# A change to a kernel

A Trainium2 kernel in raw Bass. Each change is traced through the code before it is run; then its result is given, and at the end why.

## The inputs

From the reference program:

~~~python
kernel_name = 'mk_decoder_preln_d2_seqx_r4_c01aa3'
~~~

The reference program's inputs, by name, type and shape:

~~~text
x: float32 [4, 1024, 256]
ctx_1024: float32 [4, 77, 256]
L0_attn_W_in: float32 [256, 1024]
L0_attn_conv_w: float32 [512, 4]
L0_attn_conv_b: float32 [512]
L0_attn_W_xproj: float32 [512, 48]
L0_attn_W_dt: float32 [16, 512]
L0_attn_b_dt: float32 [512]
L0_attn_A_log: float32 [512, 16]
L0_attn_D: float32 [512]
L0_attn_W_out: float32 [512, 256]
L0_ffn_router_w: float32 [256, 8]
L0_ffn_router_b: float32 [8]
L0_ffn_expert_w: float32 [8, 256, 256]
L0_ffn_expert_b: float32 [8, 256]
L1_attn_wq: float32 [256, 256]
L1_attn_wk: float32 [256, 256]
L1_attn_wv: float32 [256, 256]
L1_attn_wo: float32 [256, 256]
L1_xattn_Wq: float32 [256, 256]
L1_xattn_bq: float32 [256]
L1_xattn_Wk: float32 [256, 256]
L1_xattn_bk: float32 [256]
L1_xattn_Wv: float32 [256, 256]
L1_xattn_bv: float32 [256]
L1_xattn_Wo: float32 [256, 256]
L1_xattn_bo: float32 [256]
L1_ffn_wg: float32 [8, 256]
L1_ffn_bg: float32 [8]
L1_ffn_Wgate: float32 [8, 1024, 256]
L1_ffn_Wup: float32 [8, 1024, 256]
L1_ffn_Wdown: float32 [8, 256, 1024]
~~~

## The kernel

This version passes the check below. Parts that the changes do not touch are left out, as marked.

~~~python
from contextlib import ExitStack
import concourse.bass as bass
from concourse import mybir
import numpy as np
F32 = mybir.dt.float32
F32R = mybir.dt.float32r
BF16 = mybir.dt.bfloat16
I32 = mybir.dt.int32
U32 = mybir.dt.uint32
ALU = mybir.AluOpType
ACT = mybir.ActivationFunctionType
AX = mybir.AxisListType
P = 128
NB, SEQ, D = 4, 1024, 256
TOK = NB * SEQ
NT = TOK // P
KD = D // P
CH = 512
TC = CH // P
NCH = TOK // CH
# ... lines 21 to 32 left out
def after(eng, sem, i, per, k=None):
    eng.wait_ge(sem, i * per + (per if k is None else k))
def free(eng, sem, i, per, back=2):
    if not isinstance(i, int) or i >= back:
        eng.wait_ge(sem, (i - back + 1) * per)
def n_positive(n):
    return not isinstance(n, int) or n > 0
# ... lines 40 to 43 left out
        self.ident = self.sb(ctx, "ident", [P, P])
# ... lines 45 to 51 left out
    def sb(self, ctx, name, shape, dt=F32):
        return ctx.enter_context(self.nc.sbuf_tensor(name, shape, dt))
    def ps(self, ctx, name, shape, dt=F32):
        return ctx.enter_context(self.nc.psum_tensor(name, shape, dt))
    def sem(self, ctx, name):
        self.in_use.append(self.nc.alloc_semaphore(name=name))
        return self.in_use[-1]
# ... lines 59 to 63 left out
    def __init__(self, K, ctx, tag, heads_apart=False):
        nc = K.nc
        self.K, self.nc, self.heads_apart = K, nc, heads_apart
        sb = lambda n, s, d=F32: K.sb(ctx, f"{tag}_{n}", s, d)
# ... lines 68 to 74 left out
        sem = lambda n: K.sem(ctx, f"{tag}_{n}")
# ... lines 76 to 111 left out
    def scalar(self, eng, i, p, s_used=None, per_used=None):
# ... lines 113 to 119 left out
def load_and_constants(K):
    nc, io = K.nc, K.io
    with ExitStack() as c:
        s_x, s_c = K.sem(c, "ld_x"), K.sem(c, "ld_c")
# ... lines 124 to 136 left out
        def _(eng):
            eng.wait_ge(s_c, 1)
            nc.gpsimd.affine_select(out=K.ident[:, :], in_=K.ident[:, :], compare_op=ALU.not_equal, fill=1.0,
                                    base=0, pattern=[[-1, P]], channel_multiplier=1)
            nc.gpsimd.iota(K.iota8[:, :], pattern=[[1, 8]], base=0, channel_multiplier=0,
                           allow_small_or_imprecise_dtypes=True)
# ... lines 143 to 155 left out
def mamba(K):
    nc, io, R = K.nc, K.io, K.resid
    DI = io["mb_D"].shape[0]
    ME = DI // P
# ... lines 160 to 164 left out
    PAIRS = NST // 2
# ... lines 166 to 168 left out
    LAST = NCH - 1
    assert ME == TC == 4 and CPB == 2 and NCH > 2 and TAPS <= CH
    START = [("LN0", 0), ("LN1", 0), ("XC1", 0), ("XC2", 0), ("XC0", 0), ("XC3", 0), ("LN0", 1), ("LN1", 1),
# ... lines 172 to 183 left out
    with ExitStack() as c:
        sb = lambda n, s, d=F32: K.sb(c, f"mb_{n}", s, d)
        sem = lambda n: K.sem(c, f"mb_s_{n}")
# ... lines 187 to 215 left out
        s_w, s_in, s_x1, s_x2, s_a, s_set, s_diag, s_stats, s_mv, s_veps, s_rstd, s_xn = (
# ... lines 217 to 222 left out
        s_c = [sem(f"c{j}") for j in range(PAIRS)]
# ... lines 224 to 226 left out
        PLACE = {("LN0", 0): 6, ("LN1", 0): 0, ("XC1", 0): 1, ("XC2", 0): 2, ("XC0", 0): 3, ("XC3", 0): 4, ("LN0", 1): 5,
# ... lines 228 to 233 left out
        def bank_free(eng, name, ch):
            if (name, ch) not in START:
                eng.wait_ge(s_read, use(name, ch) - 1)
            else:
                before = [n for n in START[:START.index((name, ch))] if PLACE[n] == PLACE[name, ch]]
# ... lines 239 to 282 left out
        def step_sizes(eng, unit, ch, m):
            nth = ch * ME + m
# ... lines 285 to 295 left out
        def _(eng):
# ... lines 297 to 303 left out
            def moments(ch):
# ... lines 305 to 320 left out
            def scans(G):
# ... lines 322 to 324 left out
                if ch % 2 == 0:
                    eng.wait_ge(s_dec, 2 * G + 2)
                    both = lambda T: T[r][:, :, :].rearrange("p k t -> p (k t)")
# ... lines 328 to 424 left out
        def _(eng):
# ... lines 426 to 493 left out
            def rounded(ch, m):
                nth = ch * ME + m
# ... lines 496 to 501 left out
            def logarithm(ch, m):
                nth = ch * ME + m
# ... lines 504 to 617 left out
            def transpose(ch, k):
                if k == 0:
                    eng.wait_ge(s_xn, (ch + 1) * TC)
                bank_free(eng, f"LN{k}", ch)
                for t in range(TC):
                    last = nc.tensor.transpose(psum(f"LN{k}", ch)[:, t * P:(t + 1) * P], xn[:, t, k * P:(k + 1) * P], K.ident[:, :])
                last.then_inc(s_A, 1)
# ... lines 625 to 747 left out
        self.eng, self.sem, self.i, self.size, self.n = eng, sem, i, size, 0
# ... lines 749 to 759 left out
def _context_and_route(K, table):
    nc, io, R = K.nc, K.io, K.resid
    NE = io["t1_w"].shape[0]
    RB = 4
# ... lines 764 to 772 left out
    with ExitStack() as c:
        sb = lambda n, s, d=F32: K.sb(c, f"cr_{n}", s, d)
        sem = lambda n: K.sem(c, f"cr_{n}")
# ... lines 776 to 778 left out
        ones, before = sb("ones", [P, P]), sb("before", [P, P])
# ... lines 780 to 800 left out
        s_in, s_set, s_A, s_read, s_h, s_gelu, s_g, s_o, s_res, s_shift = (
# ... lines 802 to 807 left out
        s_out = [sem(f"out{q}") for q in range(RB)]
# ... lines 809 to 948 left out
        def _(eng):
# ... lines 950 to 964 left out
            def scatter(ch):
# ... lines 966 to 968 left out
                for t in range(TC):
                    nc.gpsimd.indirect_dma_start(K.h1_sorted, bass.IndirectOffsetOnAxis(ap=slot[q][:, t:t + 1], axis=0),
                                                 rows_[q][:, t, :], None).then_inc(s_out[q], 16)
# ... lines 972 to 978 left out
            nc.gpsimd.affine_select(out=before[:, :], in_=before[:, :], compare_op=ALU.is_ge, fill=0.0, base=-1,
                                    pattern=[[1, P]], channel_multiplier=-1).then_inc(s_set, 1)
# ... lines 981 to 988 left out
            for q in range(RB):
                eng.wait_ge(s_out[q], NCH // RB * 16 * TC)
        @block.scalar
        def _(eng):
# ... lines 993 to 997 left out
            def normalise(ch):
                q = ch % RB
                eng.wait_ge(s_shift, ch + 1)
                if ch >= RB:
                    eng.wait_ge(s_out[q], ch // RB * 16 * TC)
# ... lines 1003 to 1039 left out
        def _(eng):
# ... lines 1041 to 1086 left out
            eng.wait_ge(s_in, ALL_IN)
# ... lines 1088 to 1105 left out
def _expert_units(K, table):
    nc, io = K.nc, K.io
    NE = io["t1_w"].shape[0]
    BUFS = 4
    with ExitStack() as c:
        sb = lambda n, s, d=F32: K.sb(c, f"eu_{n}", s, d)
        sem = lambda n: K.sem(c, f"eu_{n}")
# ... lines 1113 to 1118 left out
        to = [sb(f"to{q}", [P, 2], U32) for q in range(BUFS)]
# ... lines 1120 to 1123 left out
        s_w, s_h, s_out = ([sem(f"{n}{q}") for q in range(BUFS)] for n in ("ws", "hs", "out"))
        s_in, s_set, s_mine, s_tp, s_hT, s_o, s_y, s_blank, s_meta = (
# ... lines 1126 to 1130 left out
        def _(eng):
            for i, n in enumerate(SLOTS1):
# ... lines 1133 to 1137 left out
                eng.dma_start(h[q][:, 0:n, :], K.h1_sorted[bass.ds(r, n * P), :].rearrange("(a p) d -> p a d", p=P)).then_inc(s_h[q], 16)
        @block.gpsimd
        def _(eng):
            nc.gpsimd.iota(number[:, :], pattern=[[0, 1]], base=0, channel_multiplier=1,
                           allow_small_or_imprecise_dtypes=True).then_inc(s_set, 1)
            nc.gpsimd.iota(aside[:, :, :], pattern=[[P, 2 * BUFS]], base=0, channel_multiplier=1,
                           allow_small_or_imprecise_dtypes=True).then_inc(s_set, 1)
            for i, n in enumerate(SLOTS1):
                q = i % BUFS
                eng.wait_ge(s_meta, i + 1)
                for a in range(n):
                    eng.wait_ge(s_y, upto[i] + a + 1)
                    nc.gpsimd.indirect_dma_start(K.y1_tokens, bass.IndirectOffsetOnAxis(ap=to[q][:, a:a + 1], axis=0),
                                                 y[q][:, a, :], None).then_inc(s_out[q], 16)
            for i in range(len(SLOTS1) - BUFS, len(SLOTS1)):
                eng.wait_ge(s_out[i % BUFS], written[i])
        @block.scalar
        def _(eng):
            eng.wait_ge(s_set, 3)
            eng.dma_start(b[0:NE, :], io["t1_b"]).then_inc(s_in, 16)
            for i in range(len(SLOTS1)):
# ... lines 1159 to 1162 left out
                eng.dma_start(w[q][:, :, :], io["t1_w"][bass.ds(x, 1), :, :].rearrange("a (k p) n -> p (a k) n", p=P)).then_inc(s_w[q], 16)
        @block.vector
        def _(eng):
# ... lines 1166 to 1168 left out
            def addresses(i):
                q, n = i % BUFS, SLOTS1[i]
                eng.wait_ge(s_h[q], 16 * (i // BUFS + 1))
                if i >= BUFS:
                    eng.wait_ge(s_out[q], written[i - BUFS])
# ... lines 1174 to 1192 left out
        def _(eng):
# ... lines 1194 to 1217 left out
            eng.wait_ge(s_in, 16)
# ... lines 1219 to 1223 left out
class SlotTable:
    def __init__(self, K, ctx, tag, twos, ones, ne, served=0):
        self.nc, self.twos, self.ones, self.ne, self.upto = K.nc, twos, ones, ne, twos + (ones + 1) // 2
        self.served = served
        sb = lambda n, shape: K.sb(ctx, f"{tag}_{n}", shape)
        self.region = sb("region", [P, ne])
        self.number, self.unit, self.base, self.count = sb("number", [P, 64]), sb("unit", [P, ne]), sb("base", [P, ne]), sb("count", [P, ne])
# ... lines 1231 to 1238 left out
    def numbers(self, eng):
        self.nc.gpsimd.iota(self.number[:, :], pattern=[[1, 64]], base=0, channel_multiplier=0,
                            allow_small_or_imprecise_dtypes=True).then_inc(self.s_number, 1)
# ... lines 1242 to 1300 left out
def self_attention(K):
    with ExitStack() as c:
        q_rows, k_rows = (K.sb(c, f"sa_{n}_rows", [P, NT // 2, 2, D]) for n in ("q", "k"))
        v_dram = K.nc.dram_tensor("sa_v_dram", [TOK, D], F32).ap()
        _project_qkv(K, q_rows, k_rows, v_dram)
        _attend(K, q_rows, k_rows, v_dram)
def _project_qkv(K, q_rows, k_rows, v_dram):
    nc, io = K.nc, K.io
    with ExitStack() as c:
        ln = LayerNormFront(K, c, "qk", heads_apart=True)
        sb = lambda n, s, d=F32: K.sb(c, f"qk_{n}", s, d)
        sem = lambda n: K.sem(c, f"qk_{n}")
        w = sb("w", [P, KD, 3, D])
        v_rows = [sb(f"v_rows{p}", [P, TC, D]) for p in range(2)]
# ... lines 1315 to 1317 left out
        s_in, s_mm, s_q, s_v = (sem(n) for n in ("in", "mm", "q", "v"))
        s_out = [sem(f"out{p}") for p in range(2)]
# ... lines 1320 to 1323 left out
        def _(eng):
            def gathered(i):
                src = K.y1_tokens[0:TOK, :].rearrange("(p t) d -> p t d", p=P)[:, i * TC:(i + 1) * TC, :]
                eng.dma_start(y[i][:, :, :], src).then_inc(s_y[i], 16)
            gathered(0)
            for n, name in enumerate(("sa_wqT", "sa_wkT", "sa_wvT")):
                eng.dma_start(w[:, :, n, :], io[name].rearrange("(k p) n -> p k n", p=P)).then_inc(s_in, 16)
# ... lines 1331 to 1344 stand in the diff
                row = K.resid[:, i * TC + t, :]
                nc.vector.scalar_tensor_tensor(row, y[i][:, t, :], K.gate[:, i * TC + t:i * TC + t + 1], row, ALU.mult, ALU.add).then_inc(s_add, 1)
            eng.wait_ge(s_add, TC * (i + 1))
        def front(i, p):
            return ([("vector", lambda eng: gather(eng, i, p)), ("vector", lambda eng: ln.statistics(eng, i, p)), ("gpsimd", lambda eng: ln.gpsimd(eng, i, p))],
                    [("vector", lambda eng: ln.normalise(eng, i, p))],
                    [("tensor", lambda eng: ln.tensor(eng, i, p)), ("scalar", lambda eng: ln.scalar(eng, i, p, s_mm, TC))])
        def project(i, p, t):
            n = i * TC + t
            def rows_of(rows_):
                return rows_[:, bass.ds(i * (TC // 2) + t // 2, 1), t % 2, :].rearrange("p a d -> p (a d)")
            def pe(eng):
                if t == 0:
                    after(eng, ln.s_xnT, i, KD)
                if t >= 2 or n_positive(i):
# ... lines 1360 to 1366 left out
                                            start=(k == 0), stop=(k == KD - 1))
                last.then_inc(s_mm, 1)
            def dve(eng):
                after(eng, s_mm, i, TC, t + 1)
                nc.vector.tensor_scalar(rows_of(q_rows), pQK[t % 2][:, 0, :], 0.25, None, ALU.mult).then_inc(s_q, 1)
                nc.vector.tensor_copy(rows_of(k_rows), pQK[t % 2][:, 1, :]).then_inc(s_q, 1)
            def act(eng):
                if t == 0 and i >= 2:
                    eng.wait_ge(s_out[p], (i // 2) * (16 * TC))
                after(eng, s_mm, i, TC, t + 1)
                nc.scalar.copy(v_rows[p][:, t, :], pV[t % 2][:, :]).then_inc(s_v, 1)
            return [("tensor", pe), ("vector", dve), ("scalar", act)]
        def step(i, p, more=True):
            ahead = front(i + 1, 1 - p) if more else ([], [], [])
            tile = [project(i, p, t) for t in range(TC)]
            return [ahead[0], tile[0], ahead[1], tile[1], tile[2], ahead[2], tile[3]]
        def emit(name, eng):
# ... lines 1384 to 1396 left out
        def _(eng):
            eng.wait_ge(s_in, 48)
            emit("tensor", eng)
def _attend(K, q_rows, k_rows, v_dram):
    nc, io, R = K.nc, K.io, K.resid
    HD = 16
    C16 = D // HD
    ROWS = P // 2
    NPOS = ROWS * C16
    QB = NPOS // P
    RB = ROWS // QB
    NEG = -3e38
    HALF = NPOS // 2
    R32 = ROWS // 2
    TURN = 4
    NE = 5
    with ExitStack() as c:
        sb = lambda n, s, d=F32: K.sb(c, f"at_{n}", s, d)
# ... lines 1415 to 1426 stand in the diff
        qT = [sb(f"qT{p}", [P, 2, NPOS], F32R) for p in range(2)]
        kT = [sb(f"kT{p}", [P, 2, NPOS], F32R) for p in range(2)]
        nmrow = [sb(f"nmrow{p}", [P, NPOS], F32R) for p in range(2)]
        nmT = [sb(f"nmT{p}", [4 * QB, P], F32R) for p in range(2)]
        v = [sb(f"v{p}", [P, 2, QB, 32]) for p in range(TURN)]
        nm_of = sb("nm_of", [P, 2, 2, QB])
# ... lines 1433 to 1438 stand in the diff
        wei = sb("wei", [P, 2, C16 // 2, HD])
        weiT = sb("weiT", [P, 2, 2, ROWS])
        pF = [K.ps(c, f"at_pF{q}", [P, 512]) for q in range(2)]
        pS = [K.ps(c, f"at_pS{a}", [P, 512]) for a in range(2)]
        pE = [K.ps(c, f"at_pE{a}", [P, 512]) for a in range(2)]
        pO = [K.ps(c, f"at_pO{q}", [P, 512]) for q in range(2)]
        (s_in, s_c, s_m, s_ord, s_oT, s_half, s_hl, s_t, s_tA, s_tD, s_sc, s_max, s_nm, s_nmT, s_nmc, s_st, s_ex, s_fix, s_pv,
         s_ob, s_bk, s_tot, s_inv, s_wei, s_wT, s_wTc, s_f, s_res) = (sem(n) for n in (
# ... lines 1447 to 1453 stand in the diff
        row_of = lambda T, i: flat(T[:, bass.ds(i, 1), :])
        side = lambda a: slice(a * ROWS, (a + 1) * ROWS)
        S_PARTS = [(qb, w0, min((qb + 1) * P, w0 + 512)) for qb in range(QB) for w0 in range(0, (qb + 1) * P, 512)]
        NSP = len(S_PARTS)
        S_SIZES = [3, 3, 2, 3, 3, 3, 3, 2, 2]
        S_ORDER, extra, count = [], 1, [0, 0]
        for size in S_SIZES:
            for a in [1, 0] + [extra] * (size - 2):
                S_ORDER.append((count[a], a))
                count[a] += 1
            extra = 1 - extra if size % 2 else extra
        NS = len(S_ORDER)
        assert NS == 2 * NSP and count == [NSP, NSP]
        S_AT = [sum(S_SIZES[:n]) for n in range(len(S_SIZES) + 1)]
# ... lines 1468 to 1475 left out
        LAST = {(hf, acc_of(hf, kb)): (hf, kb) for s in SLOTS for hf, kb in s}
        FIRST = {}
        for s in SLOTS:
            for hf, kb in s:
                FIRST.setdefault((hf, acc_of(hf, kb)), (hf, kb))
        BY_ACT, BY_DVE = [0, 1, 2, 4, 5, 6], [3, 7]
        def turned(eng, pair, g):
            if g in BY_ACT:
# ... lines 1484 to 1493 stand in the diff
                eng.wait_ge(s_nmc, 2 * pair - 1)
            elif g == 1 and (not isinstance(pair, int) or pair >= 2):
                eng.wait_ge(s_res, 2 * pair - 3)
            elif g == 1 and pair == 1:
                turned(eng, 0, 7)
            for cc in range(4):
                part = qk_hl[:, lo + cc, w, :, :, :, :].rearrange("p a x y d -> p (a x y d)").bitcast(F32)
                last = nc.tensor.transpose(bank[:, cc * P:(cc + 1) * P], part, K.ident[:, :])
            last.then_inc(s_t, 1)
        def turn(eng, copy, pair, b, g, signal):
            w, lo, bank = g // 4, 4 * (g % 4), pF[g % 2]
            if g in (0, 3) and (not isinstance(pair, int) or pair >= 2):
                eng.wait_ge(s_st, 2 * NG * (2 * pair - 2))
            eng.wait_ge(s_t, 8 * pair + g + 1)
            if w == 0:
                copy(qT[b][:, :, :].rearrange("x h (b c r) -> x c (h b) r", c=C16, r=RB)[:, lo:lo + 4, :, :],
                     bank[:, :].rearrange("x (c k r) -> x c k r", c=4, r=RB)).then_inc(signal, 1)
# ... lines 1511 to 1516 stand in the diff
            diag = w1 == (qb + 1) * P
            b, h = x // 2 % 2, x % 2
            if k == 0 and h == 0:
# ... lines 1520 to 1541 stand in the diff
            if n_positive(t):
                eng.wait_ge(s_nmT, t)
            nc.vector.tensor_tensor(nm[:, :, :], nm_of[:, 0, :, :], nm_of[:, 1, :, :], ALU.min).then_inc(s_nm, 1)
            eng.wait_ge(s_nm, 3 * t + 1)
            nc.vector.tensor_copy(nm_hl[:, :, 0, :], nm[:, :, :]).then_inc(s_nm, 1)
            eng.wait_ge(s_nm, 3 * t + 2)
            nc.vector.tensor_tensor(nm_hl[:, :, 1, :], nm[:, :, :], nm_hl[:, :, 0, :].bitcast(F32), ALU.subtract).then_inc(s_nm, 1)
        def pe_max(eng, t):
# ... lines 1550 to 1554 left out
            nc.tensor.transpose(pF[0][0:4 * QB, 0:P], nm_hl[:, :, :, :].rearrange("p a x b -> p (a x b)").bitcast(F32),
                                K.ident[:, :]).then_inc(s_nmT, 1)
        def act_max(eng, t, x):
            eng.wait_ge(s_nmT, t + 1)
            nc.scalar.copy(nmT[x % 2][:, :], pF[0][0:4 * QB, 0:P]).then_inc(s_nmc, 1)
        def sp_max(eng, t, x):
# ... lines 1561 to 1563 left out
            for a in range(2):
                eng.dma_start(nmrow[x % 2][a * ROWS:a * ROWS + 2, :].bitcast(F32).rearrange("x (b q) -> x b q", q=P),
                              nmT[x % 2][a * 2 * QB:(a + 1) * 2 * QB, :].bitcast(F32)).then_inc(s_row[x % 2], 16)
        def sp_v(eng, t, x):
            if not isinstance(t, int) or t >= TURN:
                eng.wait_ge(s_pv, NG * (t - TURN + 1))
            for a in range(2):
                src = v_dram[bass.ds(t * P + a * ROWS, ROWS), :].rearrange("(kb r) (c d) -> (r c) kb d", r=RB, d=HD)
                eng.dma_start(v[x % TURN][:, a, :, 0:HD], src).then_inc(s_v[x % TURN], 16)
        def pe_exponent(eng, t, x, g, a):
# ... lines 1574 to 1576 left out
            if g or n_positive(t):
# ... lines 1578 to 1583 left out
            for n, (at, w, kb, q0) in enumerate(parts):
                nc.tensor.matmul(pE[a][:, at:at + w], kT[b][side(a), h, kb * P:(kb + 1) * P], qT[b][side(a), h, q0:q0 + w],
                                 start=(n == 0), stop=False, skip_group_check=True)
            for n, (at, w, kb, q0) in enumerate(parts):
                last = nc.tensor.matmul(pE[a][:, at:at + w], two_ones[side(a), :], nmrow[h][side(a), q0:q0 + w],
                                        start=False, stop=n == len(parts) - 1, skip_group_check=True)
            last.then_inc(s_st, 1)
        def act_exponent(eng, t, g, a):
            eng.wait_ge(s_st, t * 2 * NG + 2 * g + a + 1)
            if a == 0 and (g >= NE or n_positive(t)):
                back = g - NE if g >= NE else max(x for x in range(NG) if x % NE == g) - NG
                eng.wait_ge(s_pv, t * NG + back + 1)
            nc.scalar.activation(e[g % NE][:, a, :], pE[a][:, :], ACT.Exp).then_inc(s_ex, 1)
        def pool_keep(eng, t, g):
            eng.wait_ge(s_ex, t * 2 * NG + 2 * g + 2)
            at = 0
            for hf, kb in SLOTS[g]:
                block = e[g % NE][:, :, at:at + P].rearrange("k a (c r) -> k a c r", r=RB)
# ... lines 1602 to 1616 stand in the diff
        def pe_product(eng, t, x, use, g):
            if g == 0:
                eng.wait_ge(s_v[x % TURN], 32 * use + 32)
                if n_positive(t):
                    eng.wait_ge(s_ob, 2 * t)
# ... lines 1622 to 1625 left out
            for hf, kb in SLOTS[g]:
                w = width(hf, kb)
                for a in range(2):
                    acc = acc_of(hf, kb)
                    j = 2 * a + acc
                    first, final = FIRST[hf, acc] == (hf, kb), LAST[hf, acc] == (hf, kb)
                    last = nc.tensor.matmul(pO[hf][32 * j:32 * j + 32, HALF - w:HALF], v[x % TURN][:, a, kb, :],
                                            e[g % NE][:, a, at:at + w], start=first, stop=final, skip_group_check=True)
                    if first and w < HALF:
                        last = nc.tensor.matmul(pO[hf][32 * j:32 * j + 32, 0:HALF - w], zero_bf[:, :],
                                                ident_bf[:, 0:HALF - w], start=False, stop=True, skip_group_check=True)
                at += w
            last.then_inc(s_pv, 1)
        def left(f):
            return (o_sb[:, :, f, :].rearrange("x c (b r) -> x c b r", r=RB),
                    pO[f][:, :].rearrange("x (b c r) -> x c b r", c=C16, r=RB))
        def act_left(eng, t):
            eng.wait_ge(s_pv, NG * t + NG)
            if n_positive(t):
# ... lines 1645 to 1652 left out
        def dve_total(eng, t, half):
            back = pF[half][:, :].rearrange("p (k n d) -> p k d n", n=2, d=32)[:, :, 0:HD + 1, :]
            eng.wait_ge(s_bk, 2 * t + half + 1)
            nc.vector.tensor_reduce(total[:, 4 * half:4 * half + 4, :, :].rearrange("p c a d -> p (c a) d"), back,
                                    axis=AX.X, op=ALU.add).then_inc(s_tot, 1)
        def dve_divide(eng, t):
# ... lines 1659 to 1661 left out
            nc.vector.reciprocal(inv[:, :, :], total[:, :, :, HD]).then_inc(s_inv, 1)
# ... lines 1663 to 1665 left out
            nc.vector.tensor_tensor(wei[:, :, :, :].rearrange("p a c d -> p c a d"), total[:, :, :, 0:HD],
                                    inv[:, :, :].unsqueeze(3).to_broadcast([P, C16 // 2, 2, HD]), ALU.mult).then_inc(s_wei, 1)
# ... lines 1668 to 1672 left out
        def act_wei(eng, t):
# ... lines 1674 to 1676 left out
            nc.scalar.copy(weiT[:, :, :, :].rearrange("p c a r -> p a c r"),
                           pF[1][:, 0:D].rearrange("p (a c r) -> p a c r", a=2, c=2)).then_inc(s_wTc, 1)
# ... lines 1679 to 1684 left out
        def dve_add(eng, t):
            eng.wait_ge(s_f, t + 1)
            row = row_of(R, t)
            nc.vector.tensor_tensor(row, row, pF[1][:, D:2 * D], ALU.add).then_inc(s_res, 1)
        def dve_stats(eng, t):
            eng.wait_ge(s_res, t + 1)
            if t >= 2:
                eng.wait_ge(s_moments, t - 1)
            nc.vector.bn_stats(stats[:, t % 2, :], row_of(R, t)).then_inc(s_bn, 1)
        def dve_moments(eng, t):
            eng.wait_ge(s_bn, t + 1)
            nc.vector.bn_aggr(K.cross.moments[:, t, :], stats[:, t % 2, :]).then_inc(s_moments, 1)
        def tensor(eng, i, x, use, pair, before=True, nxt=True, far=True):
            turns = far and x % 2 == 0
            def group(g):
                ahead = 1 if g < 6 else 2
                on = nxt if g < 6 else far
                base = S_AT[g + 3] if g < 6 else S_AT[g - 6]
# ... lines 1703 to 1763 left out
        def scalar(eng, i, x, pair, before=True, nxt=True, far=True):
# ... lines 1765 to 1777 left out
        def vector(eng, i, x, pair, before=True, nxt=True, far=True):
            turns = far and x % 2 == 0
            def scores(g, lo, hi):
                ahead = 1 if g < 6 else 2
                if nxt if g < 6 else far:
                    base = S_AT[g + 3] if g < 6 else S_AT[g - 6]
# ... lines 1784 to 1805 left out
            if before:
# ... lines 1807 to 1809 left out
            if before:
                dve_stats(eng, i - 1)
        def gpsimd(eng, i, x, pair, splits=True):
            split = lambda lo, hi: [pool_split(eng, pair, n) for n in range(lo, hi) if splits]
# ... lines 1814 to 1829 left out
        def sync(eng, i, x, nxt=True, far=True):
            if far:
                sp_v(eng, i + 2, x + 2)
            if nxt:
                sp_max(eng, i + 1, x + 1)
        FULL = 2
        flags = lambda i: dict(nxt=i + 1 < NT, far=i + 2 < NT)
# ... lines 1837 to 1852 stand in the diff
            for i in range(FULL, NT):
                fill_rows(K, eng, K.h_sorted, i - FULL, NT - FULL, s_blanks)
                sync(eng, i, i, **flags(i))
                if 8 <= i < 8 + 3 * CrossConstants.PARTS and i % 3 == 2:
                    K.cross.load(eng, (i - 8) // 3, s_cross)
            eng.wait_ge(s_blanks, 16 * (NT - FULL))
# ... lines 1859 to 1895 stand in the diff
                dve_score(eng, 0, k)
            dve_max_parts(eng, 0)
            for k in range(HEAD):
                dve_score(eng, 1, k)
            for i in range(NT):
                vector(eng, i, i, i // 2 + 1, before=i > 0, **flags(i))
# ... lines 1902 to 1907 left out
        def _(eng):
            for g in BY_ACT:
                turn(eng, nc.scalar.copy, 0, 0, g, s_tA)
            act_max(eng, 0, 0)
            for i in range(NT):
                scalar(eng, i, i, i // 2 + 1, before=i > 0, **flags(i))
            act_left(eng, NT - 1)
# ... lines 1915 to 1931 stand in the diff
                tensor(eng, i, i, i // TURN, i // 2 + 1, before=i > 0, **flags(i))
            pe_product(eng, NT - 1, NT - 1, (NT - 1) // TURN, NG - 1)
            eng.wait_ge(s_ob, 2 * NT)
            eng.wait_ge(s_tot, 2 * NT - 2)
# ... lines 1936 to 1940 left out
class CrossConstants:
    PARTS = 5
    def __init__(self, K, ctx):
        sb = lambda n, shape: K.sb(ctx, f"xc_{n}", shape)
        NE = K.io["t2_router"].shape[1]
        self.moments = sb("moments", [P, NT, 2])
# ... lines 1947 to 1951 left out
    def load(self, eng, part, s_cross):
        io = self.io
        def start(dst, src):
            self.loads += 1
            eng.dma_start(dst, src).then_inc(s_cross, 16)
        def matrix(dst, name):
            start(dst[:, :, :], io[name].rearrange("(k p) n -> p k n", p=P))
        if part == 0:
            for k in range(KD):
                start(self.ctxT[:, k, :, :], io["ctxT"][:, k * P:(k + 1) * P, :].rearrange("b p s -> p b s"))
        elif part == 1:
# ... lines 1963 to 1974 left out
def fill_rows(K, eng, sorted_, part, parts, s_fill):
    rows = sorted_.shape[0] // P
    lo, hi = part * rows // parts, (part + 1) * rows // parts
    dst = sorted_.rearrange("(p a) d -> p a d", p=P)[:, lo:hi, :]
    eng.dma_start(dst, K.blank[:, :].unsqueeze(1).to_broadcast([P, hi - lo, ROW])).then_inc(s_fill, 16)
# ... lines 1980 to 1992 left out
def _cross_attention(K, table, load_weights):
    nc, io, R = K.nc, K.io, K.resid
    HD = 16
    NH = D // HD
    HM = P // HD
    NE = io["t2_router"].shape[1]
    SCALE = float(HD) ** -0.5
    RB = 4
    DRAIN = 42
    CLOSER = 2
    def chunk_at(n, lag, first=0):
        last = NCH - 1
# ... lines 2005 to 2020 left out
    with ExitStack() as c:
        sb = lambda n, s, d=F32: K.sb(c, f"xa_{n}", s, d)
        sem = lambda n: K.sem(c, f"xa_{n}")
# ... lines 2024 to 2028 left out
        ones, before = sb("ones", [P, P]), sb("before", [P, P])
        ktwo = sb("ktwo", [P, KD, NB, 2, CTX])
        v = sb("v", [CTX, NB, HM, 2, 2 * HD])
        qT = [sb(f"qT{q}", [P, KD, CH]) for q in range(2)]
        top = sb("top", [P, NH])
        e = [sb(f"e{q}", [P, NH, CTX]) for q in range(3)]
        kT = e[2][:, 0:KD * NB, :].rearrange("p (k b) s -> p k b s", b=NB)
# ... lines 2036 to 2054 left out
        pS = K.ps(c, "xa_pS", [P, 4, 512])
        pT = [K.ps(c, f"xa_pT{q}", [P, CH]) for q in range(2)]
        pM, pO = K.ps(c, "xa_pM", [P, 512]), K.ps(c, "xa_pO", [P, 512])
        s_in, s_set, s_kT, s_kTc, s_kp, s_vp, s_vc = (sem(n) for n in ("in", "set", "kTp", "kTc", "kp", "vp", "vc"))
# ... lines 2059 to 2061 left out
        s_best, s_index, s_f, s_behind, s_e2, s_whole, s_w0, s_row, s_chosen, s_pairs, s_sofar = (
            sem(n) for n in ("best", "index", "f", "behind", "e2", "whole", "w0", "row", "chosen", "pairs", "sofar"))
        s_picked, s_slotf, s_slot, s_meta, s_table = (sem(n) for n in ("picked", "slotf", "slot", "meta", "table"))
        s_zero, s_bo, s_logit, s_home = sem("zero"), sem("bos"), sem("logits"), sem("home")
        s_out = [sem(f"out{q}") for q in range(RB)]
# ... lines 2067 to 2070 left out
        def _(eng):
            eng.dma_start(bv[:, :], io["xa_bv"].partition_broadcast(P)).then_inc(s_in, 16)
            eng.dma_start(bo[:, :], io["xa_bo"].partition_broadcast(P)).then_inc(s_in, 16)
# ... lines 2074 to 2080 left out
        def _(eng):
# ... lines 2082 to 2086 left out
            def moments(ch):
# ... lines 2088 to 2099 left out
            def largest(n):
# ... lines 2101 to 2103 left out
                nc.vector.tensor_reduce(of_group(top), scores, axis=AX.X, op=ALU.max).then_inc(s_top, 1)
            def subtract(n):
# ... lines 2106 to 2108 left out
                nc.vector.tensor_tensor(e[n % 3][:, :, :].rearrange("p (r x) s -> p r x s", r=4), scores,
                                        of_group(top).unsqueeze(3).to_broadcast([P, 4, 4, CTX]), ALU.subtract).then_inc(s_sub, 1)
            def sums(n):
# ... lines 2112 to 2114 left out
                nc.vector.tensor_reduce(total[:, :], e[n % 3][:, :, :], axis=AX.X, op=ALU.add).then_inc(s_tot, 1)
# ... lines 2116 to 2125 left out
            def normalise(ch):
                q = ch % RB
                eng.wait_ge(s_rs, ch + 1)
                if ch >= RB:
                    eng.wait_ge(s_out[q], ch // RB * 16 * TC * TOP)
                for t in range(TC):
                    nc.vector.tensor_scalar(rows_[q][:, t, 0:D], R[:, ch * TC + t, :], mv[:, t, 0:1], rstd[:, t:t + 1],
                                            ALU.subtract, ALU.mult).then_inc(s_rows, 1)
# ... lines 2134 to 2144 left out
            def numbers(ch):
                eng.wait_ge(s_index, (ch + 1) * TC)
                nc.vector.tensor_copy(index_f[:, :, :], index[:, :, 0:TOP]).then_inc(s_f, 1)
                nc.vector.tensor_tensor(behind[:, :], best[:, :, 1], best[:, :, 0], ALU.subtract).then_inc(s_behind, 1)
# ... lines 2149 to 2168 left out
            def shares(ch):
# ... lines 2170 to 2179 left out
                nc.vector.scalar_tensor_tensor(rows_[q][:, :, D + 1], e2[:, :], 1.0, rows_[q][:, :, D], ALU.subtract, ALU.mult).then_inc(s_row, 1)
# ... lines 2181 to 2185 left out
            def slots_of(ch):
                eng.wait_ge(s_picked, ch + 1)
                nc.vector.tensor_reduce(slot_f[:, :, :], picked[:, :, :, :], axis=AX.X, op=ALU.add).then_inc(s_slotf, 1)
            def whole_slots(ch):
                eng.wait_ge(s_slotf, ch + 1)
                if ch >= RB:
                    eng.wait_ge(s_out[ch % RB], ch // RB * 16 * TC * TOP)
                nc.vector.tensor_copy(slot[ch % RB][:, :, :], slot_f[:, :, :]).then_inc(s_slot, 1)
# ... lines 2194 to 2201 left out
            nc.vector.memset(before[:, :], 1.0).then_inc(s_set, 1)
            nc.vector.memset(sofar[0][:, 0, :], 0.0).then_inc(s_zero, 1)
            eng.wait_ge(s_rs0, 1)
            for t in range(TC):
                nc.vector.tensor_scalar(xn[:, t, :], R[:, t, :], moments0[:, t, 0:1], rstd0[:, t:t + 1], ALU.subtract, ALU.mult).then_inc(s_xn, 1)
            nc.vector.memset(v[:, :, :, :, :], 0.0)
            eng.wait_ge(s_set, 5)
            nc.vector.tensor_reduce(own2[:, :], own[:, :].rearrange("p (r a) -> p a r", a=2), axis=AX.X, op=ALU.add).then_inc(s_set, 1)
            eng.wait_ge(s_set, 6)
            for m in range(KD):
                eng.wait_ge(s_kTc, m + 1)
                for a in range(2):
                    nc.vector.tensor_scalar(ktwo[:, m, :, a, :], kT[:, m, :, :], own2[:, a:a + 1], None, ALU.mult).then_inc(s_kp, 1)
# ... lines 2215 to 2220 left out
            for n in range(DRAIN):
# ... lines 2222 to 2224 left out
                if n == 0:
                    eng.wait_ge(s_in, 32)
# ... lines 2227 to 2270 left out
        def _(eng):
# ... lines 2272 to 2281 left out
            def normalise(ch):
                eng.wait_ge(s_rs0, 2)
                eng.wait_ge(s_A, NTH["LN1", ch - 1] + 1)
                for t in range(TC):
                    tile = ch * TC + t
                    nc.gpsimd.tensor_scalar(xn[:, t, :], R[:, tile, :], moments0[:, tile, 0:1], rstd0[:, tile:tile + 1],
                                            ALU.subtract, ALU.mult).then_inc(s_xn, 1)
# ... lines 2289 to 2302 left out
            nc.gpsimd.affine_select(out=before[:, :], in_=before[:, :], compare_op=ALU.is_ge, fill=0.0, base=-1,
                                    pattern=[[1, P]], channel_multiplier=-1).then_inc(s_set, 1)
# ... lines 2305 to 2308 left out
            nc.gpsimd.affine_select(out=own[:, :], in_=own[:, :], compare_op=ALU.is_ge, fill=0.0, base=0,
                                    pattern=[[-HD, HM]], channel_multiplier=1).then_inc(s_set, 1)
            eng.wait_ge(s_set, 4)
            nc.gpsimd.affine_select(out=own[:, :], in_=own[:, :], compare_op=ALU.is_ge, fill=0.0, base=HD - 1,
                                    pattern=[[HD, HM]], channel_multiplier=-1).then_inc(s_set, 1)
# ... lines 2314 to 2419 left out
        def _(eng):
# ... lines 2421 to 2424 left out
            def scores(n):
# ... lines 2426 to 2430 left out
                for m in range(KD):
                    for r in range(4):
                        part = slice(32 * r, 32 * r + 32)
# ... lines 2434 to 2541 left out
def _expert_slots(K, table, weights, s_w, load_weights):
# ... lines 2543 to 2547 left out
    LAST = len(SLOTS) - 1
    with ExitStack() as c:
        sb = lambda n, s, d=F32: K.sb(c, f"et_{n}", s, d)
        sem = lambda n: K.sem(c, f"et_{n}")
# ... lines 2552 to 2559 left out
        other, to = [sb(f"other{q}", [P, 2]) for q in range(2)], [sb(f"to{q}", [P, 2], U32) for q in range(2)]
# ... lines 2561 to 2568 left out
        s_out = [sem(f"out{q}") for q in range(2)]
        pC = K.ps(c, "et_pC", [P, 512])
        s_tp, s_hT, s_gu, s_silu, s_m, s_o, s_y, s_second, s_share, s_missed, s_below, s_count, s_other, s_blank, s_set, s_meta = (
# ... lines 2572 to 2594 left out
        def _(eng):
            nc.gpsimd.iota(row[:, :], pattern=[[0, 2]], base=0, channel_multiplier=1, allow_small_or_imprecise_dtypes=True)
            nc.gpsimd.iota(unpaid[:, :], pattern=[[0, 1]], base=P - 1 - TOK, channel_multiplier=-1, allow_small_or_imprecise_dtypes=True)
            nc.gpsimd.iota(down_from[:, :], pattern=[[-1, P]], base=P - 1, channel_multiplier=0,
                           allow_small_or_imprecise_dtypes=True).then_inc(s_set, 1)
# ... lines 2600 to 2663 left out
            def transpose(i):
                q, w = i % 2, SLOTS[i]
                eng.wait_ge(s_h[q], (i // 2) * 16 + 16)
                if i > 0:
                    eng.wait_ge(s_hT, i)
                for k in range(KD):
                    for a in range(w):
                        last = nc.tensor.transpose(pT[:, k, a * P:(a + 1) * P], h[q][:, a, k * P:(k + 1) * P], K.ident[:, :])
                last.then_inc(s_tp, 1)
# ... lines 2673 to 2719 left out
        K = Kernel(nc, ctx, io)
# ... lines 2721 to 2724 left out
        K.cross = CrossConstants(K, ctx)
# ... lines 2726 to 2760 left out
~~~

## The check

Each version is built for the chip and then run in the instruction-level simulator with its race detector on. The run must end, and the outputs must be finite and agree with the reference within bounds. A version can fail by a data race, a semaphore race, a deadlock, NaN or inf, wrong values, a read of memory that it has not written, or a refusal by the build. The simulator fills memory that was never written with NaN and refuses most reads of bytes that still belong to an earlier tile.

## Change 1, to the kernel above

~~~diff
--- before.py
+++ after.py
@@ -1331,14 +1331,15 @@
             def tail(i, p):
                 after(eng, s_v, i, TC)
                 for t in range(TC):
-                    of_pair = v_dram[bass.ds(i * CH + (t // 2) * 2 * P, 2 * P), :].rearrange("(h a r) d -> a h r d", h=2, a=2)
-                    eng.dma_start(of_pair[t % 2], v_rows[p][:, t, :]).then_inc(s_out[p], 16)
+                    for h in range(2):
+                        first = i * CH + (t // 2) * 2 * P + h * P + t % 2 * (P // 2)
+                        eng.dma_start(v_dram[first:first + P // 2, :], v_rows[p][h * (P // 2):(h + 1) * (P // 2), t, :]).then_inc(s_out[p], 16)
             for i in range(1, NCH):
                 gathered(i)
             for i in range(NCH):
                 tail(i, i % 2)
             for p in range(2):
-                eng.wait_ge(s_out[p], 16 * TC * (NCH // 2))
+                eng.wait_ge(s_out[p], 32 * TC * (NCH // 2))
         def gather(eng, i, p):
             eng.wait_ge(s_y[i], 16)
             for t in range(TC):
@@ -1415,12 +1416,10 @@
         sem = lambda n: K.sem(c, f"at_{n}")
         wo = sb("wo", [P, KD, D])
         ident_bf = sb("ident_bf", [P, P], BF16)
-        after_bf = sb("after_bf", [P, P], BF16)
         ident_half = sb("ident_half", [P, 2, P], BF16)
         after_half = sb("after_half", [P, 2, P], BF16)
         zero_bf = sb("zero_bf", [P, 32], BF16)
-        order_row = sb("order_row", [P, P])
-        order_col = sb("order_col", [P, 1])
+        order_col = sb("order_col", [P, 2])
         number_row = sb("number_row", [P, P])
         two_ones = sb("two_ones", [P, P], F32R)
         qk_hl = sb("qk_hl", [P, C16, 2, 2, 2, 2, HD], F32R)
@@ -1433,6 +1432,7 @@
         nm = sb("nm", [P, 2, QB])
         nm_hl = sb("nm_hl", [P, 2, 2, QB], F32R)
         e = [sb(f"e{g}", [P, 2, 512]) for g in range(NE)]
+        order_row = [e[0][:, 0, h * P:(h + 1) * P] for h in range(2)]
         o_sb = sb("o_sb", [P, C16, 2, R32])
         total = sb("total", [P, C16 // 2, 2, HD + 1])
         inv = sb("inv", [P, C16 // 2, 2])
@@ -1447,7 +1447,7 @@
              "in", "c", "m", "ord", "ordT", "half", "hl", "t", "tA", "tD", "sc", "max", "nms", "nmTs", "nmc", "st", "ex", "fix", "pv",
              "ob", "bk", "tot", "invs", "weis", "wT", "wTc", "f", "res"))
         s_row, s_blanks = [sem(f"row{p}") for p in range(2)], sem("blanks")
-        s_cross, s_bn, s_moments = sem("cross"), sem("bn"), sem("moments")
+        s_cross, s_bn, s_moments, s_const, s_hlk = sem("cross"), sem("bn"), sem("moments"), sem("const"), sem("hlk")
         stats = sb("stats", [P, 2, 6])
         s_v = [sem(f"v{p}s") for p in range(TURN)]
         flat = lambda a: a.rearrange("p a d -> p (a d)")
@@ -1484,10 +1484,14 @@
                 eng.wait_ge(s_tA, pair * len(BY_ACT) + BY_ACT.index(g) + 1)
             else:
                 eng.wait_ge(s_tD, pair * len(BY_DVE) + BY_DVE.index(g) + 1)
+        def splits_to(pair, n):
+            return n + 1 + (8 * pair - 4 if pair else 0)
         def pe_turn(eng, pair, g):
             w, lo, bank = g // 4, 4 * (g % 4), pF[g % 2]
-            if g % 4 == 0:
-                eng.wait_ge(s_hl, 8 * pair + 4 + g)
+            if g == 4 and pair == 0:
+                eng.wait_ge(s_hlk, 4)
+            elif g % 4 == 0:
+                eng.wait_ge(s_hl, splits_to(pair, 3 + g))
             if g >= 2:
                 turned(eng, pair, g - 2)
             elif g == 0 and n_positive(pair):
@@ -1511,6 +1515,10 @@
             else:
                 copy(kT[b][:, :, :].rearrange("x h (r c) -> x (h r) c", c=C16)[:, :, lo:lo + 4],
                      bank[:, :].rearrange("x (c k) -> x k c", c=4)).then_inc(signal, 1)
+        def score_bank(t, k):
+            a = S_ORDER[k][1]
+            nth = len([x for x in range(k) if S_ORDER[x][1] == a])
+            return (pE if t == 0 and nth % 2 else pS)[a]
         def pe_score(eng, t, x, pair, k):
             n, a = S_ORDER[k]
             qb, w0, w1 = S_PARTS[n]
@@ -1520,22 +1528,25 @@
                 turned(eng, pair, 6)
                 turned(eng, pair, 7)
             before = [x for x in range(k) if S_ORDER[x][1] == a]
-            if before:
+            if t == 0 and len(before) >= 2:
+                eng.wait_ge(s_max, before[-2] + 1)
+            elif t > 0 and before:
                 eng.wait_ge(s_max, t * NS + before[-1] + 1)
             elif n_positive(t):
                 eng.wait_ge(s_max, (t - 1) * NS + max(x for x in range(NS) if S_ORDER[x][1] == a) + 1)
-            last = nc.tensor.matmul(pS[a][:, 0:w1 - w0], qT[b][side(a), h, qb * P:(qb + 1) * P], kT[b][side(a), h, w0:w1],
+            out = score_bank(t, k)
+            last = nc.tensor.matmul(out[:, 0:w1 - w0], qT[b][side(a), h, qb * P:(qb + 1) * P], kT[b][side(a), h, w0:w1],
                                     start=True, stop=not diag)
             if diag:
                 for h in range(2):
-                    last = nc.tensor.matmul(pS[a][:, w1 - w0 - P:w1 - w0], ident_half[side(a), h, :], after_half[side(a), h, :],
+                    last = nc.tensor.matmul(out[:, w1 - w0 - P:w1 - w0], ident_half[side(a), h, :], after_half[side(a), h, :],
                                             start=False, stop=h == 1)
             last.then_inc(s_sc, 1)
         def dve_score(eng, t, k):
             n, a = S_ORDER[k]
             qb, w0, w1 = S_PARTS[n]
             eng.wait_ge(s_sc, t * NS + k + 1)
-            nc.vector.tensor_reduce(nm_of[:, w0 // 512, a, qb:qb + 1], pS[a][:, 0:w1 - w0], axis=AX.X,
+            nc.vector.tensor_reduce(nm_of[:, w0 // 512, a, qb:qb + 1], score_bank(t, k)[:, 0:w1 - w0], axis=AX.X,
                                     op=ALU.max, negate=True).then_inc(s_max, 1)
         def dve_max_parts(eng, t):
             eng.wait_ge(s_max, t * NS + NS)
@@ -1602,15 +1613,25 @@
                 nc.gpsimd.affine_select(out=block, in_=block, compare_op=ALU.is_ge, fill=0.0, base=0,
                                         pattern=[[0, 2], [1, C16], [C16, RB]], channel_multiplier=-1).then_inc(s_fix, 1)
                 at += width(hf, kb)
-        def pool_split(eng, pair, n):
+        def split_parts(pair, n):
             w, lo, a = n // 4, n // 2 % 2, n % 2
             both = (q_rows, k_rows)[w][:, bass.ds(pair, 1), a, :].rearrange("p o (c d) -> p (o c) d", d=HD
                                                                            ).unsqueeze(2).to_broadcast([P, C16, 2, HD])
             part = lambda x: (qk_hl[:, :, 0, a, :, x, :], qk_hl[:, :, 1, a, x, :, :])[w]
-            if n == 0 and n_positive(pair):
+            return both, part, lo
+        def dve_split(eng, n):
+            both, part, lo = split_parts(0, n)
+            if lo:
+                eng.wait_ge(s_hlk, n - 5)
+                nc.vector.tensor_tensor(part(1), both, part(0).bitcast(F32), ALU.subtract).then_inc(s_hlk, 1)
+            else:
+                nc.vector.tensor_copy(part(0), both).then_inc(s_hlk, 1)
+        def pool_split(eng, pair, n):
+            both, part, lo = split_parts(pair, n)
+            if n == 0 and pair > 0:
                 eng.wait_ge(s_t, 8 * pair)
             if lo:
-                eng.wait_ge(s_hl, 8 * pair + n - 1)
+                eng.wait_ge(s_hl, splits_to(pair, n - 2))
                 nc.gpsimd.tensor_tensor(part(1), both, part(0).bitcast(F32), ALU.subtract).then_inc(s_hl, 1)
             else:
                 nc.gpsimd.tensor_copy(part(0), both).then_inc(s_hl, 1)
@@ -1837,16 +1858,11 @@
         block = c.enter_context(nc.Block())
         @block.sync
         def _(eng):
+            for t in range(2):
+                sp_v(eng, t, t)
             for k, rows_ in enumerate(io["sa_woT"].rearrange("(cp k d) n -> k cp d n", k=2, d=HD)[k] for k in range(2)):
                 for cp in range(C16 // 2):
                     eng.dma_start(wo[cp * HD:(cp + 1) * HD, k, :], rows_[cp]).then_inc(s_in, 16)
-            eng.wait_ge(s_m, 3)
-            for h in range(2):
-                for a in range(2):
-                    eng.dma_start(ident_half[side(a), h, :], ident_bf[side(h), :]).then_inc(s_half, 16)
-                    eng.dma_start(after_half[side(a), h, :], after_bf[side(h), :]).then_inc(s_half, 16)
-            for t in range(2):
-                sp_v(eng, t, t)
             sp_max(eng, 0, 0)
             for i in range(FULL):
                 sync(eng, i, i)
@@ -1859,37 +1875,42 @@
             eng.wait_ge(s_cross, 16 * K.cross.loads)
         @block.gpsimd
         def _(eng):
-            nc.gpsimd.iota(order_row[:, :].rearrange("p (c r) -> p c r", r=RB), pattern=[[1, C16], [C16, RB]], base=0,
-                           channel_multiplier=0, allow_small_or_imprecise_dtypes=True).then_inc(s_ord, 1)
+            for h in range(2):
+                nc.gpsimd.iota(order_row[h].rearrange("p (a c r) -> p a c r", a=2, r=RB), pattern=[[0, 2], [1, ROWS // RB], [C16, RB]],
+                               base=h * (ROWS // RB), channel_multiplier=0, allow_small_or_imprecise_dtypes=True).then_inc(s_ord, 1)
             nc.gpsimd.iota(number_row[:, :], pattern=[[1, P]], base=0, channel_multiplier=0,
                            allow_small_or_imprecise_dtypes=True).then_inc(s_ord, 1)
-            eng.wait_ge(s_c, 1)
+            for n in range(4):
+                pool_split(eng, 0, n)
             nc.gpsimd.tensor_copy(ident_bf[:, :], K.ident[:, :]).then_inc(s_m, 1)
-            for pair in range(2):
-                for n in range(8):
-                    pool_split(eng, pair, n)
+            for p in range(TURN):
+                nc.gpsimd.memset(v[p][:, :, :, HD:HD + 1], 1.0)
+                nc.gpsimd.memset(v[p][:, :, :, HD + 1:32], 0.0)
+            for p in range(2):
+                nc.gpsimd.memset(nmrow[p][:, :].bitcast(F32), 0.0).then_inc(s_c, 1)
+            for n in range(8):
+                pool_split(eng, 1, n)
             for i in range(NT):
                 gpsimd(eng, i, i, i // 2 + 2, splits=i // 2 + 2 < NT // 2)
         @block.vector
         def _(eng):
+            for n in range(4, 8):
+                dve_split(eng, n)
+            nc.vector.memset(ident_half[:, :, :], 0.0).then_inc(s_const, 1)
+            eng.wait_ge(s_oT, 2)
+            nc.vector.tensor_copy(order_col[:, :], pF[0][:, 0:2 * P].rearrange("p (h x) -> p h x", h=2)[:, :, 0]).then_inc(s_const, 1)
+            eng.wait_ge(s_const, 2)
+            eng.wait_ge(s_ord, 3)
+            for h in range(2):
+                nc.vector.tensor_scalar(after_half[:, h, :], number_row[:, :], order_col[:, h:h + 1], NEG, ALU.is_gt, ALU.mult).then_inc(s_half, 1)
+                for a in range(2):
+                    nc.vector.tensor_copy(ident_half[side(a), h, side(h)], K.ident[side(a), side(a)]).then_inc(s_half, 1)
             nc.vector.memset(zero_bf[:, :], 0.0)
             nc.vector.memset(nm_of[:, :, :, :], -NEG)
-            nc.vector.memset(two_ones[:, :].bitcast(F32), 0.0)
-            eng.drain().then_inc(s_c, 1)
-            eng.wait_ge(s_c, 1)
+            nc.vector.memset(two_ones[:, :].bitcast(F32), 0.0).then_inc(s_const, 1)
+            eng.wait_ge(s_const, 3)
             for a in range(2):
-                nc.vector.memset(two_ones[a * ROWS:a * ROWS + 2, :].bitcast(F32), 1.0)
-            for p in range(2):
-                nc.vector.memset(nmrow[p][:, :].bitcast(F32), 0.0)
-            for p in range(TURN):
-                nc.vector.memset(v[p][:, :, :, HD:HD + 1], 1.0)
-                nc.vector.memset(v[p][:, :, :, HD + 1:32], 0.0)
-            eng.drain().then_inc(s_c, 1)
-            eng.wait_ge(s_oT, 1)
-            eng.wait_ge(s_ord, 2)
-            nc.vector.tensor_copy(order_col[:, :], pF[0][:, 0:1]).then_inc(s_m, 1)
-            eng.wait_ge(s_m, 2)
-            nc.vector.tensor_scalar(after_bf[:, :], number_row[:, :], order_col[:, 0:1], NEG, ALU.is_gt, ALU.mult).then_inc(s_m, 1)
+                nc.vector.memset(two_ones[a * ROWS:a * ROWS + 2, :].bitcast(F32), 1.0).then_inc(s_const, 1)
             turn(eng, nc.vector.tensor_copy, 0, 0, 3, s_tD)
             turn(eng, nc.vector.tensor_copy, 0, 0, 7, s_tD)
             for k in range(NS):
@@ -1915,17 +1936,20 @@
             act_wei(eng, NT - 1)
         @block.tensor
         def _(eng):
-            eng.wait_ge(s_ord, 1)
-            nc.tensor.transpose(pF[0][:, 0:P], order_row[:, :], K.ident[:, :]).then_inc(s_oT, 1)
-            eng.wait_ge(s_in, 16 * C16)
-            eng.wait_ge(s_half, 16 * 8)
-            eng.wait_ge(s_c, 2)
-            eng.wait_ge(s_m, 3)
+            for h in range(2):
+                eng.wait_ge(s_ord, h + 1)
+                nc.tensor.transpose(pF[0][:, h * P:(h + 1) * P], order_row[h], K.ident[:, :]).then_inc(s_oT, 1)
+            eng.wait_ge(s_const, 2)
             for g in range(8):
                 pe_turn(eng, 0, g)
+            eng.wait_ge(s_half, 6)
+            eng.wait_ge(s_const, 5)
             for k in range(NS):
                 pe_score(eng, 0, 0, 0, k)
             pe_max(eng, 0)
+            eng.wait_ge(s_in, 16 * C16)
+            eng.wait_ge(s_c, 2)
+            eng.wait_ge(s_m, 1)
             for k in range(HEAD):
                 pe_score(eng, 1, 1, 0, k)
             for i in range(NT):
~~~

### Trace

**Step 1. The diff in order.**
- `tail`: one DMA per `t` becomes two (h = 0, 1), each with `.then_inc(s_out[p], 16)`. The closing sync wait goes from `16 * TC` to `32 * TC` per chunk.
- Buffers: `after_bf` goes, `order_col` becomes [P, 2], and `order_row` becomes two views of `e[0]`.
- New semaphores are `s_const` and `s_hlk`.
- `splits_to` and `pe_turn` change the counts on `s_hl`.
- `score_bank`: at t = 0 the scores alternate between `pS` and `pE`.
- `dve_split` is new; Vector splits k for pair 0.
- Sync block: `sp_v` moves first; the `s_m` wait and the half DMAs go.
- Pool block: two iotas, splits 0..3, and the memsets of `v` and `nmrow`, then `s_c`.
- Vector block: `ident_half` and `after_half` are built in place, and the drains go.
- Tensor block: the waits are rearranged.

**Step 2. Addresses of `tail`.** The old view `(h a r)` at `[t % 2]` gives row h*128 + (t%2)*64 + r for partition h*64 + r. The new `first` is i*512 + (t//2)*256 + h*128 + (t%2)*64, from partitions h*64 to h*64+63. These are the same rows, so the values agree.

**Step 3. Counts of `s_out`.** TC = 4 and NCH = 8. A chunk now makes 8 DMAs, so it adds 128 instead of 64. The closing wait is 32*4*4 = 512, which is four chunks of 128 per parity and is right. Who else waits on `s_out` here? `act` in `project`, printed as context and unaltered:
`if t == 0 and i >= 2: eng.wait_ge(s_out[p], (i // 2) * (16 * TC))`.
Run by hand:
- i = 2, p = 0: waits for 64, where chunk 0 gives 128.
- i = 4: waits for 128, where chunks 0 and 2 give 256.
- i = 6: waits for 192 of 384. Even chunk 0 plus half of chunk 2 would meet it.

The copy that follows is `nc.scalar.copy(v_rows[p][:, t, :], pV[t % 2][:, :])`, which overwrites bytes that the DMAs of chunk i-2 read.

**Step 4. Does another line order that overwrite?** `act` also waits for `s_mm`, which comes from matmuls. The matmuls depend on `ln.s_xnT`, on `s_q` and, in part, on lines left out (1360 to 1366). The printed producers of `s_q` and `s_v` are Vector and Scalar instructions, which do not wait for the stores except through the short wait of step 3. The sync queue issues `tail(0)` after `after(eng, s_v, 0, 4)` and tells Scalar nothing except through `s_out`. At i = 2, 64 can be reached after half the increments, with the t = 2 and t = 3 stores of chunk 0 still reading. The Trainium skill (DMA page) says that transfers through one queue are unordered in completion and that only the full increment shows that data has landed. At i = 2 the copies of t = 0..3 therefore race with source reads of `v_rows[0]`. Even if the DMAs finished in issue order, 64 would cover only t = 0 and 1. This is a real fault.

**Step 5. Order constants.** NPOS = 1024, QB = 8, RB = 8. View h holds at a*64 + c*8 + r the value h*8 + c + 16r, which is the old value of row h*64 + c*8 + r, repeated on both sides. The two transposes fill `pF[0]` columns 0..255, and columns 0 and 128 become `order_col`. Vector waits `s_oT` 2, then `s_const` 2 before reading `order_col`. PE waits `s_const` 2 before reusing `pF[0]`. `ident_half` gets a 64-wide identity at columns `side(h)`, as before, after the memset that `s_const` covers. `s_half` gets 2*(1+2) = 6, the awaited number.

**Step 6. `e[0]` under `order_row`.** Pool writes it, PE reads it after `s_ord`, and `act_exponent` writes it after `s_st`, a later PE increment. PE matmuls complete in order by the skill's tensor page. Closed.

**Step 7. Split counts.** Pair 0 on Pool makes 4; n = 2 and 3 wait for 1 and 2. On Vector, n = 6 and 7 wait `s_hlk` 1 and 2. Pair 1: n = 2 waits 5, n = 6 waits 9, and PE waits 8 and 12. All match 4 + n + 1. The overwrite of `qk_hl` waits `s_t` 8.

**Step 8. Alternating score banks.** With two banks per side, a third use waits for `before[-2]`, whose reduce read the same bank. The first `pE` write by exponents follows `pe_max`, and `nm` follows all NS maxima through `dve_max_parts`, although the opening waits of `pe_max` are left out. At t = 1 the scores use `pS` only and wait for the last read of that side. Nothing is wrong here in the printed lines.

**Step 9. `nmrow` memsets.** The old sync waited `s_m` 3, which followed the Vector drain after the memsets. Now Pool zeroes `nmrow` and increments `s_c`, while PE's `eng.wait_ge(s_c, 2)` stands after `pe_max(eng, 0)`. The printed chain to `sp_max(eng, 0, 0)` (scores, `s_nm`, `s_nmT`, `s_nmc`) needs only Pool's iotas and first four splits. Does anything order the DMA into rows 0..1 and 64..65 after the Pool memset? No printed line does. The opening lines of `sp_max` are left out, so this is a likely second race, not a proven one.

**Step 10. `v` memsets.** They touch columns 16..31, and `sp_v` writes 0..15. PE waits `s_c` 2 before products, and those increments follow the `v` memsets on Pool. Closed.

**Step 11. Weighing.** The fault of step 4 is met first, in the projection, before the attention block starts. It rests on printed lines: increments doubled, one of two waits not. The same short wait can also be met by different subsets of eight DMA increments, so a semaphore-race report is the near alternative. The overwritten `v_rows` is an unordered write against a DMA read on any model of DMA order. Nothing hangs, since the awaited value is too small rather than too large. The forecast is a data race on `v_rows`, with `nmrow` as a possible later one.

Verdict before the run: it fails with a data race (chance of passing: 4 in 100).

### Result

The version failed with a semaphore race.

~~~text
SemaphoreRace: Activation (I-10809) waits for semaphore $177 qk_out0 >= 64, which can be met by SP (I-10406) (incremented it to 16), SP (I-10407) (incremented it to 32), SP (I-10408) (incremented it to 48), SP (I-10409) (incremented it to 64) and also by SP (I-10410) (incremented it to 80), SP (I-10411) (incremented it to 96), SP (I-10412) (incremented it to 112), SP (I-10413) (incremented it to 128): on hardware the wait may pass after either.
~~~

## Trying a fix

Step 3 found it: Activation's wait for 64 on `qk_out0` is the `act` wait at i = 2, while SP's eight chunk-0 stores, I-10406 to I-10413, reach 128. The wait must become `32 * TC` per chunk. Step 9's likely gap on `nmrow` is closed too, by a sync wait on `s_c`.

~~~diff
--- before.py
+++ after.py
@@ -1374,5 +1374,5 @@
             def act(eng):
                 if t == 0 and i >= 2:
-                    eng.wait_ge(s_out[p], (i // 2) * (16 * TC))
+                    eng.wait_ge(s_out[p], (i // 2) * (32 * TC))
                 after(eng, s_mm, i, TC, t + 1)
                 nc.scalar.copy(v_rows[p][:, t, :], pV[t % 2][:, :]).then_inc(s_v, 1)
@@ -1864,4 +1864,5 @@
                 for cp in range(C16 // 2):
                     eng.dma_start(wo[cp * HD:(cp + 1) * HD, k, :], rows_[cp]).then_inc(s_in, 16)
+            eng.wait_ge(s_c, 2)
             sp_max(eng, 0, 0)
             for i in range(FULL):
~~~

The Scalar waits become 128, 256 and 384 on each parity, exactly the increments of all earlier chunks, and the next chunk's stores follow through `s_v`. The wait for `s_c` 2 needs only Pool's opening work, which waits for nothing from sync, so no deadlock is expected. The remaining risk is a fault in the attention block that the first one hid, resting on left-out lines. Chance of passing: 85 in 100.

The patched version passed the check.

The run confirms that the check accepts both hunks together; the patched version was not run on a chip. The new wait counts every store of the earlier chunks of that parity, so hunk 1 cures the reported fault. Hunk 2 rests partly on left-out opening lines of `sp_max`, and no run tested it alone, so its need is not proven. It gives up any overlap of the first `nmrow` DMAs with Pool's memsets.

## Why change 1 failed

The rule behind the check's message, for DMA increments like these, is that an increment which a wait does not count must be ordered after the wait, or after the increments that it counts. The other four stores of chunk 0 are ordered after neither. Before the change a chunk made four stores, so 16 * TC per chunk was the full count. The next stores on that parity follow `s_v`, which Scalar raises only after its wait.

The DMA page says that only the full count shows all data landed. A chip could therefore store chunk 2's v rows in chunk 0's place: harm is possible there, not run.

The trace in hindsight. Steps 3 and 4 found the right wait and arithmetic, and step 11 even named the semaphore race as "the near alternative". Step 11 went wrong in ranking "a data race on `v_rows`" first. The check's list has a separate entry for a semaphore race, and step 3 had already shown a wait for half of a chunk's increments. The printed `tail` has no wait on SP between those stores, so that entry fits.

Step 9 suspected a lost order between Pool's `nmrow` memsets and `sp_max`. The patched version adds `eng.wait_ge(s_c, 2)` there, but no run shown reported that race, and the opening lines of `sp_max` are not printed.

To carry over. When a change splits one DMA into several on the same semaphore, recount every wait on that semaphore, the buffer-reuse wait as well as the closing one. A wait for part of an unordered batch of DMA increments is itself a semaphore race, before any question of overwritten bytes.
